# A change to a kernel

A Trainium2 kernel in raw Bass. Each change is traced through the code before it is run; then its result is given, and at the end why.

## The inputs

From the reference program:

~~~python
kernel_name = 'mk_vit_tower_d2_tok_img768_r4_23af67'
~~~

The reference program's inputs, by name, type and shape:

~~~text
x: float32 [32, 3, 112, 112]
L0_tok_W: float32 [192, 768]
L0_attn_fwd_W_in: float32 [768, 192]
L0_attn_fwd_conv_w: float32 [384, 4]
L0_attn_fwd_conv_b: float32 [384]
L0_attn_fwd_W_x: float32 [44, 384]
L0_attn_fwd_W_dt: float32 [384, 12]
L0_attn_fwd_b_dt: float32 [384]
L0_attn_fwd_A_log: float32 [384, 16]
L0_attn_fwd_D: float32 [384]
L0_attn_fwd_W_out: float32 [192, 384]
L0_attn_bwd_W_in: float32 [768, 192]
L0_attn_bwd_conv_w: float32 [384, 4]
L0_attn_bwd_conv_b: float32 [384]
L0_attn_bwd_W_x: float32 [44, 384]
L0_attn_bwd_W_dt: float32 [384, 12]
L0_attn_bwd_b_dt: float32 [384]
L0_attn_bwd_A_log: float32 [384, 16]
L0_attn_bwd_D: float32 [384]
L0_attn_bwd_W_out: float32 [192, 384]
L0_attn_ln_g: float32 [192]
L0_attn_ln_b: float32 [192]
L0_ffn_phi: float32 [192, 64, 1]
L0_ffn_scale: float32 [1]
L0_ffn_w1: float32 [64, 192, 768]
L0_ffn_b1: float32 [64, 768]
L0_ffn_w2: float32 [64, 768, 192]
L0_ffn_b2: float32 [64, 192]
L1_attn_ln1_w: float32 [192]
L1_attn_ln1_b: float32 [192]
L1_attn_ln2_w: float32 [192]
L1_attn_ln2_b: float32 [192]
L1_attn_decay: float32 [192]
L1_attn_first: float32 [192]
L1_attn_Wk_a: float32 [192, 192]
L1_attn_Wv_a: float32 [192, 192]
L1_attn_Wr_a: float32 [192, 192]
L1_attn_Wo_a: float32 [192, 192]
L1_attn_Wk_f: float32 [768, 192]
L1_attn_Wv_f: float32 [192, 768]
L1_attn_Wr_f: float32 [192, 192]
L1_ffn_ln1_g: float32 [192]
L1_ffn_ln1_b: float32 [192]
L1_ffn_in_w: float32 [576, 192]
L1_ffn_in_b: float32 [576]
L1_ffn_out_w: float32 [192, 192]
L1_ffn_out_b: float32 [192]
L1_ffn_mlp_w1: float32 [192, 768]
L1_ffn_mlp_b1: float32 [768]
L1_ffn_mlp_w2: float32 [768, 192]
L1_ffn_mlp_b2: float32 [192]
L1_ffn_ln2_g: float32 [192]
L1_ffn_ln2_b: float32 [192]
L1_ffn_gate_w: float32 [4, 192]
L1_ffn_gate_b: float32 [4]
L1_ffn_exp_w1: float32 [4, 192, 768]
L1_ffn_exp_b1: float32 [4, 768]
L1_ffn_exp_w2: float32 [4, 768, 192]
L1_ffn_exp_b2: float32 [4, 192]
~~~

## The kernel

This version passes the check below. Parts that the changes do not touch are left out, as marked.

~~~python
from contextlib import ExitStack
import numpy as np
import concourse.bass as bass
from concourse import mybir
F32 = mybir.dt.float32
BF16 = mybir.dt.bfloat16
I32 = mybir.dt.int32
ALU = mybir.AluOpType
ACT = mybir.ActivationFunctionType
AX = mybir.AxisListType
IMAGES, TOKENS, D = 32, 49, 192
T = IMAGES * TOKENS
TILE = 2 * TOKENS
NT = T // TILE
NQ, TQ = 4, 4
QT = TQ * TILE
CH = D // 2
PATCH_CHUNKS = 6
DI, NS, RANK, TAPS = 384, 16, 12, 4
HALF = T // 2
HI = IMAGES // 2
GROUPS = 6
UNITS = GROUPS * NS
SLOTS = 5
PAD = TOKENS + TAPS - 1
NE, HID = 64, 768
EG = 4
HEADS, HD = 12, 16
PAIR = 64 + TOKENS
NX = 4
HC = HID // 128
LN_EPS = 1e-5
ATANH = (2.00000001, 0.66666322, 0.40024595, 0.27965158, 0.28157778)
RSQRT_MAGIC = float(0x5F3759DF)
MIX_CONST = 9
RW_LOADS = 11
class Stage:
    def __init__(self, filled, taken, after=None):
        self.filled, self.taken, self.after = filled, taken, after
        self.banks, self.takers = [], []
        self.before = []
    def fill(self, pe, i):
        for stage, j in self.before[i]:
            stage.wait_taken(pe, j)
    def counted(self, who=None):
        if self.after is None:
            return 0
        n = len(self.after.takers) if who is None else self.after.takers.count(who)
        return self.after.counted(who) + n
    def wait_filled(self, eng, i):
        eng.wait_ge(self.filled, self.counted() + i + 1)
    def wait_taken(self, eng, i):
        who = self.takers[i]
        eng.wait_ge(self.taken[who], self.counted(who) + self.takers[:i + 1].count(who))
class Steps:
    def __init__(self, eng, done):
        self.eng, self.done, self.n = eng, done, 0
    def step(self, ins):
        ins.then_inc(self.done, 1)
        self.n += 1
        return self.n
    def wait(self):
        if self.n:
            self.eng.wait_ge(self.done, self.n)
    def then(self, ins):
        self.step(ins)
        self.wait()
def build_tower(nc, a, out):
    ctx = ExitStack()
    with ctx:
        def sem(name):
            return ctx.enter_context(nc.semaphore(name))
        def sb(name, shape, dt=F32):
            return ctx.enter_context(nc.sbuf_tensor(name, shape, dt))
        h = sb("h", [TILE, NT, D])
        ident = sb("ident", [128, 128])
        ones = sb("ones", [1, 128])
# ... lines 78 to 85 left out
        ARENA = 49400
        arena = sb("arena", [128, ARENA])
        psum = [ctx.enter_context(nc.psum_tensor(f"ps{k}", [128, 1024], F32)) for k in range(4)]
        class Region:
            def __init__(self, at=0):
                self.at = at
            def take(self, parts, shape, dt=F32):
                n = int(np.prod(shape)) // (1 if dt == F32 else 2)
                view = arena[0:parts, self.at:self.at + n]
                self.at += n
                assert self.at <= ARENA, self.at
                if dt != F32:
                    view = view.bitcast(dt)
                if len(shape) == 2:
                    view = view.rearrange("p (a b) -> p a b", b=shape[1])
                elif len(shape) == 3:
                    view = view.rearrange("p (a b c) -> p a b c", b=shape[1], c=shape[2])
                return view
        def bank(k, parts=128, lo=0, hi=512, p0=0):
            return psum[k // 2][p0:parts, (k % 2) * 512 + lo:(k % 2) * 512 + hi]
        def two(k, parts, n, p0=0):
            return psum[k // 2][p0:parts, 0:n]
        R = Region()
# ... lines 109 to 141 left out
        R = Region()
# ... lines 143 to 167 left out
        SEG = IMAGES + HI
        W = SEG * TOKENS
        R = Region()
# ... lines 171 to 190 left out
        R = Region()
        R.at = rw_end - 9 * HALF - 5 * W - 6 * (W + 2)
# ... lines 193 to 195 left out
        gate = R.take(TILE, [2, D])
        R = Region(x1_end)
        x5two = R.take(CH + 1, [2, 2 * T])
        x5 = R.take(TILE, [NT, D])
        xb_ = R.take(TILE, [NT, D])
        x5T = R.take(CH + 1, [2, T])
        in_w = R.take(CH + 1, [2, 3 * D])
        o_w = R.take(CH + 1, [2, D])
        aff5 = R.take(CH, [4, 2])
        mlp1 = [R.take(CH + 1, [2, HID]) for _ in range(2)]
        mlp2 = [R.take(128, [HC, D]) for _ in range(2)]
        mlp2b = [R.take(TILE, [D]) for _ in range(2)]
        gate_w = R.take(CH + 1, [2, NX])
        top = R.at
        hid = [R.take(128, [HC, T]) for _ in range(2)]
        glog = R.take(TILE, [NT, NX])
        gcmp = R.take(TILE, [NT, NX])
        grank = R.take(TILE, [NT, NX])
        comb = R.take(TILE, [NT, NX])
        gm = R.take(TILE, [NT])
        R = Region(top)
# ... lines 217 to 229 left out
        last_user = [None] * 8
        def stage(name, *engines):
            return Stage(sem(f"{name}_filled"), {e: sem(f"{name}_taken_{e}") for e in engines})
        def use(s, banks, taker):
            prior = [last_user[b] for b in banks if last_user[b] is not None]
            s.before.append(list(dict.fromkeys(prior)))
            s.banks.append(banks)
            s.takers.append(taker)
            for b in banks:
                last_user[b] = (s, len(s.banks) - 1)
        def items(name, n, taker, at=0, of=8, after=None):
            s = stage(name, taker) if after is None else Stage(after.filled, after.taken, after)
            for i in range(n):
                use(s, [at + i % of], taker)
            return s
# ... lines 245 to 254 left out
        NG = NE // EG
# ... lines 256 to 283 left out
        s_pv, s_cx, s_ow = stage("ctx", "dve"), stage("ctxT", "act"), stage("attno", "dve")
# ... lines 285 to 293 left out
                    else:
                        use(s, [small % 2], taker)
                        small += 1
        s_mT = items("mlpT", 8, "act", after=s_x5T)
        s_m1, s_m2 = [items("mlp1", 24, "act")], [items("mlp2", NT, "dve")]
        s_xmT = items("xmT", 8, "act", after=s_mT)
        s_gl = items("gate", 1, "dve")
        for e in range(NX):
            s_m1.append(items("mlp1", 24, "act", after=s_m1[e]))
            s_m2.append(items("mlp2", NT, "dve", after=s_m2[e]))
        loaded = {k: sem(f"loaded_{k}") for k in (
            "tok_w", "p0", "p1", "p2", "p3", "m0", "m1", "alog0", "alog1", "d0", "d1", "wout0", "wout1", "gb", "soft", "w1e0", "w1e1", "w2e0", "w2e1",
            "rw", "rwB", "tb", "mlpw0", "mlpw1")}
# ... lines 307 to 342 left out
        xm_ready = sem("xm_ready")
        h_plus = sem("h_plus")
        out_done = sem("out_done")
        block = ctx.enter_context(nc.Block())
        def cols(i):
            return slice(i * TILE, (i + 1) * TILE)
        def quarter(q):
            return slice(q * QT, (q + 1) * QT)
        def gq(buf, c, q):
            return buf[:, (q // 2) * 3 + c, (q % 2) * QT:(q % 2 + 1) * QT]
        def y_bank(g):
            return 6 if g % 3 == 1 else 4
        QH = HID // 2
        EXPS = 7
        KVR = [(w, p, s) for p in range(3) for w in range(3) for s in range(2)]
        def take_xs(eng, i):
            grp, c = divmod(i, 2)
            s_xs.wait_filled(eng, i)
            src = bank(s_xs.banks[i][0], CH, 0, 512).rearrange("p (i n) -> p i n", n=NE)
            dst = xsT[0:CH, c, :, 8 * grp:8 * grp + 8].rearrange("p n i -> p i n")
            eng.tensor_copy(dst, src).then_inc(s_xs.taken["dve"], 1)
        PIECES = ((0, 0, HI), (1, HI, IMAGES), (2, IMAGES, SEG))
        @block.sync
        def _(sp):
            def load(key, dst, src):
                sp.dma_start(dst, src).then_inc(loaded[key], 16)
            load("tok_w", w_tok, a["tok_w"])
            for q in range(NQ):
                load(f"p{q}", patches[:, :, quarter(q)], a["patches"][:, :, quarter(q)])
            def load_mamba(r):
                p = ("fwd", "bwd")[r]
                load(f"m{r}", w_in, a[f"{p}_w_in"])
                load(f"m{r}", taps, a[f"{p}_conv_w"])
                load(f"m{r}", conv_b, a[f"{p}_conv_b"])
                load(f"m{r}", dt_b, a[f"{p}_b_dt"])
                for k in range(3):
                    load(f"m{r}", w_x[:, :, 32 * k:32 * k + 32], a[f"{p}_w_bc"])
                load(f"m{r}", w_x[:, :, 96:108], a[f"{p}_w_dtr"])
                load(f"m{r}", w_dt[96:108, :], a[f"{p}_w_dt"])
# ... lines 382 to 430 left out
            s_vf.wait_taken(sp, NT - 1)
            sp.wait_ge(h_plus, NT)
            load("tb", in_w[0:CH], a["in_w"])
            load("tb", in_w[CH:CH + 1, 1, :], a["in_b"])
            load("tb", o_w[0:CH], a["out_w"])
            load("tb", o_w[CH:CH + 1, 1, :], a["out_b"])
            load("tb", gate_w[0:CH], a["gate_w"])
            load("tb", gate_w[CH:CH + 1, 1, :], a["gate_b"])
            load("tb", aff5[:, 0, :], a["t_ln1_g"])
            load("tb", aff5[:, 1, :], a["t_ln1_b"])
            load("tb", aff5[:, 2, :], a["t_ln2_g"])
            load("tb", aff5[:, 3, :], a["t_ln2_b"])
            for e in range(NX + 1):
                if e >= 2:
                    s_m1[e - 2].wait_filled(sp, 23)
                    s_m2[e - 2].wait_taken(sp, NT - 1)
                b, key = e % 2, f"mlpw{e % 2}"
                load(key, mlp1[b][0:CH], a[f"mlp_w1_{e}"])
                load(key, mlp1[b][CH:CH + 1, 1, :], a[f"mlp_b1_{e}"])
                load(key, mlp2[b], a[f"mlp_w2_{e}"])
                load(key, mlp2b[b], a[f"mlp_b2_{e}"].partition_broadcast(TILE))
            for i in range(NT):
                s_m2[NX].wait_taken(sp, i)
                sp.dma_start(out[:, i, :], h[:, i, :]).then_inc(out_done, 16)
            sp.wait_ge(out_done, 16 * NT)
        @block.gpsimd
        def _(pool):
# ... lines 458 to 461 left out
            own.step(pool.memset(two_p[:, :], 2.0))
            pool.memset(ones[:, :], 1.0).then_inc(const_ready, 1)
            own.then(pool.memset(sel, 0.0))
            for k in range(3):
# ... lines 466 to 471 left out
            def du_of(r, c):
                pool.wait_ge(dt_ready, r * 3 + c + 1)
                pool.tensor_tensor(du[:, c:GROUPS:3, :], dt[:, c:GROUPS:3, :], xconv[:, c:GROUPS:3, :],
                                   ALU.mult).then_inc(du_ready, 1)
            for r in range(2):
# ... lines 477 to 490 left out
                for n in range(UNITS):
# ... lines 492 to 495 left out
                    pool.tensor_tensor(hbuf[:, u % SLOTS, :], hbuf[:, u % SLOTS, :], c_all[:, n % NS, :],
                                       ALU.mult).then_inc(times_c, 1)
            pool.wait_ge(loaded["gb"], 32)
            for i in range(NT):
                pool.tensor_tensor(hb[:, i, :], h[:, i, :], b_row, ALU.add).then_inc(hb_ready, 1)
# ... lines 501 to 564 left out
        def _(act):
            own = Steps(act, act_steps)
            def copy_out(s, i, dst, src, func=ACT.Copy, **kw):
                s.wait_filled(act, i)
                act.activation(dst, src, func, **kw).then_inc(s.taken["act"], 1)
# ... lines 570 to 574 left out
            for r in range(2):
# ... lines 576 to 615 left out
                for n in range(UNITS):
# ... lines 617 to 624 left out
                    if g % 3 == 0:
                        act.wait_ge(c_filled, (r * 2 + g // 3) * NS + j + 1)
                        if g == 3:
                            act.wait_ge(times_c, r * UNITS + 2 * NS + j + 1)
                        act.activation(c_all[:, j, :], two(6, 128, HALF), ACT.Copy).then_inc(c_ready, 1)
            for c in range(2):
                copy_out(s_phi, c, phin[:, c, :], bank(s_phi.banks[c][0], CH, 0, NE))
# ... lines 632 to 644 left out
            def expert_out(g):
                if g >= 2:
                    act.wait_ge(ys_stored[g % 2], 16 * 8 * (g // 2))
                copy_out(s_y2, g, ys[:, g % 2, :], bank(s_y2.banks[g][0], 128, 0, D))
                s_y2.wait_taken(act, g)
                for j in range(EG):
                    for par in range(2):
                        e = par * NE + EG * g + j
                        act.dma_start(ysN[e:e + 1, :, :], ys[32 * j + par:32 * j + 32:2, g % 2, :])\
                            .then_inc(ys_stored[g % 2], 16)
# ... lines 655 to 664 left out
            expert_out(NG - 1)
            act.wait_ge(loaded["rw"], 16 * 11)
            for i in range(8):
                q, c = divmod(i, 2)
# ... lines 669 to 683 left out
            for i in range(NT):
                copy_out(s_rf, i, sig[:, i, :], bank(s_rf.banks[i][0], TILE, 0, D), ACT.Sigmoid)
            for i in range(24):
                if i >= 4:
                    act.wait_ge(kf_ready, i - 3)
                copy_out(s_kf, i, relu_b[:, i % 4, :], bank(s_kf.banks[i][0], 128, 0, QT), ACT.Relu)
            act.wait_ge(loaded["tb"], 16 * 10)
            for i in range(8):
                q, c = divmod(i, 2)
                src = bank(s_x5T.banks[i][0], CH, 0, QT)
                s_x5T.wait_filled(act, i)
                act.activation(x5two[0:CH, c, 2 * q * QT:2 * (q + 1) * QT]
                               .rearrange("p (i o l) -> p i o l", o=2, l=TOKENS),
# ... lines 697 to 705 left out
            def probs(i):
                s_sc.wait_taken(act, i)
                act.activation(prob[:, i % 2], prob[:, i % 2], ACT.Exp, scale=HD ** -0.5)\
                    .then_inc(sexp, 1)
            def probs_t(i):
                if i >= 4:
                    s_pv.wait_filled(act, i - 4)
                copy_out(s_pT, i, probT[:, 6 * (i % 4):6 * (i % 4) + 6, :].rearrange("p (b g) q -> p b g q", b=2),
                         psum[3][0:TILE, :].rearrange("p (b n) -> p b n", b=2)[:, :, 0:3 * PAIR]
                         .rearrange("p b (g q) -> p b g q", q=PAIR))
            def ctx_t(i):
                v = bank(s_cx.banks[i][0], CH, 0, 2 * 128).rearrange("p (c j q) -> p c j q", c=2, j=2)
                copy_out(s_cx, i, ctxT[0:CH, :, cols(i)].rearrange("p c (j l) -> p c j l", j=2),
                         v[:, :, :, 0:TOKENS])
            for i in range(NT + 3):
                if i < NT:
                    probs(i)
                if 1 <= i <= NT:
                    probs_t(i - 1)
                if i >= 3:
                    ctx_t(i - 3)
            for i in range(8):
                q, c = divmod(i, 2)
                copy_out(s_mT, i, x5T[0:CH, c, quarter(q)], bank(s_mT.banks[i][0], CH, 0, QT))
            def hidden(e):
                s = s_m1[e]
                for i in range(24):
                    q, m = divmod(i, 6)
                    if e >= 2 and m == 0:
                        s_m2[e - 2].wait_filled(act, 4 * q + 3)
                    copy_out(s, i, hid[e % 2][:, m, quarter(q)], bank(s.banks[i][0], 128, 0, QT),
                             ACT.Gelu)
            hidden(0)
            for i in range(8):
                q, c = divmod(i, 2)
                copy_out(s_xmT, i, x5T[0:CH, c, quarter(q)], bank(s_xmT.banks[i][0], CH, 0, QT),
                         ACT.Identity, bias=aff5[:, 3, c:c + 1], scale=aff5[:, 2, c:c + 1])
            act.wait_ge(comb_sub, 1)
            act.activation(comb, comb, ACT.Exp).then_inc(comb_exp, 1)
            for e in range(1, NX + 1):
                hidden(e)
        @block.vector
        def _(dve):
            own = Steps(dve, dve_steps)
            TS, TT, STT = dve.tensor_scalar, dve.tensor_tensor, dve.scalar_tensor_tensor
            def rsqrt(dst, x, tmp):
                own.then(TS(dst.bitcast(I32), x.bitcast(I32), 1, None, ALU.logical_shift_right))
                own.then(TS(dst.bitcast(I32), dst.bitcast(I32), -1.0, RSQRT_MAGIC, ALU.mult, ALU.add))
                for _ in range(3):
                    own.then(STT(tmp, x, -0.5, dst, ALU.mult, ALU.mult))
                    own.then(TT(tmp, tmp, dst, ALU.mult))
                    own.then(STT(dst, tmp, 1.5, dst, ALU.add, ALU.mult))
            def norm_stats(src, k, ready):
                ks = slice(8 * k, 8 * k + 8)
                own.wait()
                for t in range(8):
                    ready(8 * k + t)
                    own.step(dve.bn_stats(stats[:, t, :], src[:, 8 * k + t, :]))
                own.wait()
                for t in range(8):
                    own.step(dve.bn_aggr(mv[:, 8 * k + t, :], stats[:, t, :]))
                own.wait()
                own.then(TS(lnv[:, ks], mv[:, ks, 1], LN_EPS, None, ALU.add))
                rsqrt(rstd[:, ks], lnv[:, ks], lnw[:, ks])
            def normalise(dst, src, i, factor):
                return TS(dst[:, i, :], src[:, i, :], mv[:, i, 0:1], factor[:, i:i + 1],
                          ALU.subtract, ALU.mult)
            def twice_normed(src, once, again, ready, signal):
                for k in range(2):
                    ks = slice(8 * k, 8 * k + 8)
                    norm_stats(src, k, ready)
                    own.then(TT(sc1[:, ks], mv[:, ks, 1], rstd[:, ks], ALU.mult))
                    own.then(TT(sc1[:, ks], sc1[:, ks], rstd[:, ks], ALU.mult))
                    own.then(TS(sc1[:, ks], sc1[:, ks], LN_EPS, None, ALU.add))
                    rsqrt(sc2[:, ks], sc1[:, ks], lnw[:, ks])
                    own.then(TT(sc2[:, ks], sc2[:, ks], rstd[:, ks], ALU.mult))
                    for i in range(8 * k, 8 * k + 8):
                        own.step(normalise(once, src, i, rstd))
                        normalise(again, src, i, sc2).then_inc(signal, 1)
            for k in range(2):
                norm_stats(h, k, lambda i: s_tok.wait_taken(dve, i))
                for i in range(8 * k, 8 * k + 8):
                    normalise(xh, h, i, rstd).then_inc(xh_ready, 1)
            for r in range(2):
# ... lines 790 to 796 left out
                own.wait()
                dve.wait_ge(loaded[f"m{r}"], 16 * 9)
                for q in range(NQ):
                    s_xz[r].wait_taken(dve, 6 * q + 2)
# ... lines 801 to 819 left out
                def split_bc():
                    for q in range(NQ):
                        ps = bank(s_xp[r].banks[q][0], 108, 0, QT)
                        qs = quarter(q)
                        own.then(dve.tensor_copy(bc[:, qs], ps[0:96]))
                        TT(res[0:64, q % 2, :], ps[0:64], bc[0:64, qs], ALU.subtract)\
                            .then_inc(s_xp[r].taken["dve"], 1)
                        s_xp[r].wait_taken(dve, q)
                        own.then(dve.tensor_copy(bc[0:64, qs], res[0:64, q % 2, :]))
                        TT(bc[0:32, qs], res[0:32, q % 2, :], bc[0:32, qs], ALU.subtract)\
                            .then_inc(bc_ready, 1)
                def step_size(c):
                    if c == 2:
                        dve.wait_ge(dt_ready, 3 * r + 1)
                    for q in range(NQ):
                        i = 4 * c + q
                        s_dt[r].wait_filled(dve, i)
                        TS(soft_y[:, c % 2, quarter(q)], bank(s_dt[r].banks[i][0], 128, 0, QT),
                           dt_b[:, c:c + 1], None, ALU.add).then_inc(s_dt[r].taken["dve"], 1)
                    s_dt[r].wait_taken(dve, 4 * c + 3)
                    STT(soft_e[:, c % 2, :], soft_y[:, c % 2, :], -1.0, soft_y[:, c % 2, :],
                        ALU.mult, ALU.min).then_inc(abs_done, 1)
                def inputs_of_scan(c):
                    s_c, sq_c, w_c = soft_e[:, c % 2, :], soft_r[:, c % 2, :], soft_w[:, c % 2, :]
                    dve.wait_ge(w_ready, r * 3 + c + 1)
                    for k in (3, 2, 1):
                        own.then(STT(w_c, w_c, ATANH[k], sq_c, ALU.add, ALU.mult))
                    own.then(STT(w_c, w_c, ATANH[0], s_c, ALU.add, ALU.mult))
                    y2, l2 = (v[:, c % 2, :].rearrange("p (h t) -> p h t", h=2) for v in (soft_y, soft_w))
                    STT(dt[:, c:GROUPS:3, :], y2, 0.0, l2, ALU.max, ALU.add).then_inc(dt_ready, 1)
# ... lines 850 to 856 left out
                def times_B(n):
                    u = r * UNITS + n
                    dve.wait_ge(b_filled, u + 1)
                    if u >= SLOTS:
                        dve.wait_ge(summed, u - SLOTS + 1)
                    TT(hbuf[:, u % SLOTS, :], two(2 * (u % 2), 128, HALF), du[:, n // NS, :],
                       ALU.mult).then_inc(times_b, 1)
                def scan(n):
                    u = r * UNITS + n
                    way = slice(None, None, 1 if r == 0 else -1)
                    dve.wait_ge(times_b, u + 1)
                    dve.wait_ge(dA_ready, u + 1)
                    dve.tensor_tensor_scan(hbuf[:, u % SLOTS, :][:, way], dA[:, u % 2, :][:, way],
                                           hbuf[:, u % SLOTS, :][:, way], 0.0,
                                           ALU.mult, ALU.add).then_inc(scanned, 1)
                def gate_output(g):
                    dve.wait_ge(loaded[f"d{r}"], 16)
                    dve.wait_ge(summed, r * UNITS + NS * (g + 1))
                    STT(xconv[:, g, :], xconv[:, g, :], d_skip[:, g % 3:g % 3 + 1], two(y_bank(g), 128, HALF),
                        ALU.mult, ALU.add).then_inc(y_taken, 1)
                    dve.wait_ge(y_taken, r * GROUPS + g + 1)
                    TT(zs[:, g, :], zs[:, g, :], xconv[:, g, :], ALU.mult).then_inc(gated, 1)
# ... lines 879 to 993 left out
                def way(v, r):
                    return v[:, ::1 if r == 0 else -1]
# ... lines 996 to 1055 left out
            for i in range(NT):
# ... lines 1057 to 1059 left out
                own.then(TT(gate[:, i % 2, :], bank(s_vf.banks[i][0], TILE, 0, D), sig[:, i, :], ALU.mult))
                TT(x1[:, i, :], x1[:, i, :], gate[:, i % 2, :], ALU.add).then_inc(s_vf.taken["dve"], 1)
            twice_normed(h, x5, xb_, lambda i: dve.wait_ge(h_plus, i + 1), x5_ready)
            dve.wait_ge(const_ready, MIX_CONST + 2)
            def values(i):
                s_vb.wait_filled(dve, i)
                if i >= 4:
                    s_pv.wait_filled(dve, i - 4)
                vm = vmask.rearrange("p h d -> p (h d)").unsqueeze(1).broadcast_to([TILE, 2, D])
                TT(vblk[:, 2 * (i % 4):2 * (i % 4) + 2, :],
                   bank(s_vb.banks[i][0], TILE, 0, 2 * D).rearrange("p (j n) -> p j n", j=2), vm,
                   ALU.mult).then_inc(s_vb.taken["dve"], 1)
            def heads(v):
                return v.rearrange("p (b h) l -> p b h l", b=2)
            def less_max(i):
# ... lines 1075 to 1081 left out
                for b in range(2):
                    ins = TT(prob[:, i % 2, 6 * b:6 * b + 6, :], ps[:, b],
                             mx[:, b].unsqueeze(2).broadcast_to([PAIR, 6, TOKENS]), ALU.subtract)
                    if b == 0:
                        own.step(ins)
                ins.then_inc(s_sc.taken["dve"], 1)
            def sums(i):
                dve.wait_ge(sexp, i + 1)
                own.then(dve.tensor_reduce(ssum[:, i % 2, :], prob[:, i % 2], AX.X, ALU.add))
                own.then(dve.reciprocal(rsum[:, i % 2, :], ssum[:, i % 2, :]))
            def context(i):
                s_pv.wait_filled(dve, i)
                if i >= 2:
                    s_cx.wait_filled(dve, i - 2)
                TT(ctxv[:, i % 2, :].rearrange("p (h d) -> p h d", d=HD),
                   bank(s_pv.banks[i][0], PAIR, 0, D).rearrange("p (h d) -> p h d", d=HD),
                   rsum[:, i % 2, :].unsqueeze(2).broadcast_to([PAIR, HEADS, HD]), ALU.mult)\
                    .then_inc(s_pv.taken["dve"], 1)
            def add_out(s, i):
                s.wait_filled(dve, i)
                TT(x5[:, i, :], x5[:, i, :], bank(s.banks[i][0], TILE, 0, D), ALU.add)\
                    .then_inc(s.taken["dve"], 1)
            own.wait()
            for i in range(NT + 4):
# ... lines 1106 to 1108 left out
                if 2 <= i < NT + 2:
                    context(i - 2)
                if 1 <= i <= NT:
                    sums(i - 1)
                if i >= 4:
                    add_out(s_ow, i - 4)
            dve.wait_ge(loaded["mlpw0"], 16 * 4)
            for i in range(NT):
                s_mT.wait_filled(dve, 2 * (i // TQ) + 1)
                own.step(TT(x5[:, i, :], x5[:, i, :], mlp2b[0], ALU.add))
            own.wait()
            for i in range(NT):
                add_out(s_m2[0], i)
            for k in range(2):
                norm_stats(x5, k, lambda i: s_m2[0].wait_taken(dve, i))
                for i in range(8 * k, 8 * k + 8):
                    normalise(xb_, x5, i, rstd).then_inc(xm_ready, 1)
            s_gl.wait_filled(dve, 0)
            dve.tensor_copy(glog.rearrange("p t e -> p (t e)"), bank(s_gl.banks[0][0], TILE, 0, NT * NX))\
                .then_inc(s_gl.taken["dve"], 1)
            own.step(dve.memset(grank, 0.0))
            s_gl.wait_taken(dve, 0)
            own.wait()
            for f in range(NX):
                first = glog[:, :, f:f + 1]
                if f < NX - 1:
# ... lines 1135 to 1143 left out
            own.then(dve.tensor_reduce(gm, glog, AX.X, ALU.max))
            TT(comb, glog, gm.unsqueeze(2).broadcast_to([TILE, NT, NX]), ALU.subtract).then_inc(comb_sub, 1)
            dve.wait_ge(comb_exp, 1)
            own.then(TT(comb, comb, grank, ALU.mult))
            own.then(dve.tensor_reduce(gm, comb, AX.X, ALU.add))
            own.then(dve.reciprocal(gm, gm))
            own.then(TT(comb, comb, gm.unsqueeze(2).broadcast_to([TILE, NT, NX]), ALU.mult))
            for e in range(1, NX + 1):
                dve.wait_ge(loaded[f"mlpw{e % 2}"], 16 * 4 * (e // 2 + 1))
                for i in range(NT):
                    if e == 1:
                        dve.wait_ge(h_plus, NT + i + 1)
                    else:
                        s_m2[e - 1].wait_taken(dve, i)
                    own.step(STT(h[:, i, :], mlp2b[e % 2], comb[:, i, e - 1:e], h[:, i, :],
                                 ALU.mult, ALU.add))
                own.wait()
                for i in range(NT):
                    s_m2[e].wait_filled(dve, i)
                    STT(h[:, i, :], bank(s_m2[e].banks[i][0], TILE, 0, D), comb[:, i, e - 1:e],
                        h[:, i, :], ALU.mult, ALU.add).then_inc(s_m2[e].taken["dve"], 1)
        @block.tensor
        def _(pe):
            def mm(dst, lhsT, rhs, first, last):
                return pe.matmul(dst, lhsT, rhs, start=first, stop=last)
            def transposed(s, src, ready, parts=CH, chunk=lambda c: slice(c * CH, (c + 1) * CH)):
                for i in range(8):
                    q, c = divmod(i, 2)
                    s.fill(pe, i)
                    for t in range(TQ):
                        ready(4 * q + t)
                        ins = pe.transpose(bank(s.banks[i][0], parts, t * TILE, (t + 1) * TILE),
                                           src[:, 4 * q + t, chunk(c)], ident[0:TILE, 0:TILE])
                    ins.then_inc(s.filled, 1)
            def hidden_layer(s, w, src, rows, ready):
                for i in range(24):
                    q, m = divmod(i, 6)
                    if m == 0:
                        ready(q)
                    s.fill(pe, i)
                    for c in range(2):
                        k = rows[c]
                        ins = mm(bank(s.banks[i][0], 128, 0, QT), w[0:k, c, 128 * m:128 * m + 128],
                                 src[0:k, c, quarter(q)], c == 0, c == 1)
                    ins.then_inc(s.filled, 1)
            def output_layer(s, src, w, ready):
                for i in range(NT):
                    ready(i)
                    s.fill(pe, i)
                    dst = bank(s.banks[i][0], TILE, 0, D)
                    for m in range(HC):
                        ins = mm(dst, src[:, m, cols(i)], w[:, m, :], m == 0, m == HC - 1)
                    ins.then_inc(s.filled, 1)
            pe.wait_ge(loaded["tok_w"], 16)
            for i in range(NT):
                pe.wait_ge(loaded[f"p{i // TQ}"], 16)
                s_tok.fill(pe, i)
                for c in range(PATCH_CHUNKS):
# ... lines 1202 to 1204 left out
            pe.wait_ge(const_ready, 3)
            transposed(s_xhT, xh, lambda i: pe.wait_ge(xh_ready, i + 1))
            for r in range(2):
                pe.wait_ge(loaded[f"m{r}"], 16 * 9)
                for i in range(24):
                    q, m = divmod(i, 6)
# ... lines 1211 to 1231 left out
                def spread(k, row, half, signal):
                    for lo, hi in ((0, 512), (512, HALF)):
                        ins = mm(psum[k // 2][:, lo:hi], sel[:, row, :],
                                 bc[:, half * HALF + lo:half * HALF + hi], True, True)
                    ins.then_inc(signal, 1)
                def add_state(n):
                    u, j = r * UNITS + n, n % NS
                    pe.wait_ge(times_c, u + 1)
                    g = n // NS
                    if j == 0 and y_bank(g) == 6:
                        pe.wait_ge(c_ready, (r * 2 + g // 3 + 1) * NS)
                    elif j == 0 and g > 0:
                        last = max(k for k in range(g) if y_bank(k) == 4)
                        pe.wait_ge(y_taken, r * GROUPS + last + 1)
                    for lo, hi in ((0, 512), (512, HALF)):
                        ins = mm(psum[y_bank(g) // 2][:, lo:hi], ident[:, :], hbuf[:, u % SLOTS, lo:hi], j == 0, j == NS - 1)
                    ins.then_inc(summed, 1)
# ... lines 1249 to 1328 left out
            def expert_turn(g):
                for k in range(2):
                    i = 2 * g + k
                    s_h1.wait_taken(pe, 2 * g + 1)
                    s_hT.fill(pe, i)
                    for m in range(3):
                        ins = pe.transpose(bank(s_hT.banks[i][0], 128, 128 * m, 128 * m + 128),
                                           hid_e[:, g % 2, 3 * k + m:HID:HC], ident[:, :])
                    ins.then_inc(s_hT.filled, 1)
# ... lines 1338 to 1360 left out
            for i in range(NT):
                s_cT.wait_taken(pe, i)
                s_mix.fill(pe, i)
                mm(bank(s_mix.banks[i][0], TILE, 0, D), cT[:, i, :], ysN[:, i, :], True, True)\
                    .then_inc(s_mix.filled, 1)
            transposed(s_xaT, xa, lambda i: pe.wait_ge(xa_ready, i + 1))
            pe.wait_ge(loaded["rw"], 16 * RW_LOADS)
            for i in range(18):
                w, p, part = KVR[i]
# ... lines 1370 to 1382 left out
                ins.then_inc(s_kvr.filled, 1)
            pe.wait_ge(loaded["rwB"], 16 * 6)
            pe.wait_ge(ry_ready, 3)
            for i in range(NT):
# ... lines 1387 to 1391 left out
                mm(dst, sr[64 * half:64 * half + 64, at:at + TILE], w_oB[64 * half:64 * half + 64, :],
                   False, True).then_inc(s_wo4.filled, 1)
            transposed(s_xbT, xa, lambda i: pe.wait_ge(xb_ready, i + 1))
            for i in range(NT):
                s_xbT.wait_taken(pe, 2 * (i // TQ) + 1)
                s_rf.fill(pe, i)
                for c in range(2):
                    ins = mm(bank(s_rf.banks[i][0], TILE, 0, D), xaT[:, c, cols(i)], w_rf[:, c, :],
                             c == 0, c == 1)
                ins.then_inc(s_rf.filled, 1)
            hidden_layer(s_kf, w_kf, xaT, (CH, CH), lambda q: None)
            output_layer(s_vf, kf, w_vf, lambda i: pe.wait_ge(kf_ready, 6 * (i // TQ) + 6))
            transposed(s_x5T, xb_, lambda i: pe.wait_ge(x5_ready, i + 1))
            pe.wait_ge(loaded["tb"], 16 * 10)
            pe.wait_ge(const_ready, MIX_CONST + 2)
            for i in range(16):
                q, which, c = i // 4, i // 2 % 2, i % 2
                s_x5T.wait_taken(pe, 2 * q + 1)
                s_qk.fill(pe, i)
                for k in range(2):
# ... lines 1412 to 1416 left out
            def value_rows(i):
                s_vb.fill(pe, i)
                for j in range(2):
                    at = (2 * i + j) * TILE
                    for k in range(2):
                        rows = CH + k
                        ins = mm(bank(s_vb.banks[i][0], TILE, j * D, (j + 1) * D),
                                 x5two[0:rows, k, at:at + TILE],
                                 in_w[0:rows, k, 2 * D:3 * D], k == 0, k == 1)
                ins.then_inc(s_vb.filled, 1)
            def score_rows(i):
                s_sc.fill(pe, i)
                pe.wait_ge(kblk_ready, 4 * i + 4)
                for j in range(2):
                    at = (2 * i + j) * TOKENS
                    width = 64 if j == 0 else TOKENS
                    for c in range(2):
                        ins = mm(bank(2 + 2 * (i % 2) + c, 64 * j + width, 0, 6 * TOKENS, 64 * j),
                                 qT[:, c, at:at + width], kblk[:, 4 * (i % 2) + 2 * j + c, :], True, True)
                ins.then_inc(s_sc.filled, 1)
            def prob_turn(i):
                pe.wait_ge(sexp, i + 1)
                s_pT.fill(pe, i)
                for g in range(6):
                    ins = pe.transpose(bank(6 + g // 3, TILE, g % 3 * PAIR, (g % 3 + 1) * PAIR),
                                       prob[:, i % 2, 2 * g:2 * g + 2, :].rearrange("p h l -> p (h l)"),
                                       ident[0:PAIR, 0:PAIR])
                ins.then_inc(s_pT.filled, 1)
            def context_rows(i):
                s_pv.fill(pe, i)
                s_pT.wait_taken(pe, i)
                s_vb.wait_taken(pe, i)
                for j in range(2):
                    width = 64 if j == 0 else TOKENS
                    for g in range(6):
                        ins = mm(bank(s_pv.banks[i][0], 64 * j + width, 32 * g, 32 * g + 32, 64 * j),
                                 probT[:, 6 * (i % 4) + g, 64 * j:64 * j + width],
                                 vblk[:, 2 * (i % 4) + j, 32 * g:32 * g + 32], True, True)
                ins.then_inc(s_pv.filled, 1)
            def context_turn(i):
                s_cx.fill(pe, i)
                s_pv.wait_taken(pe, i)
                for c in range(2):
                    ins = pe.transpose(bank(s_cx.banks[i][0], CH, 128 * c, 128 * c + PAIR),
                                       ctxv[:, i % 2, c * CH:(c + 1) * CH], ident[0:PAIR, 0:PAIR])
                ins.then_inc(s_cx.filled, 1)
            def attention_out(i):
                s_ow.fill(pe, i)
                s_cx.wait_taken(pe, i)
                for k in range(2):
                    ins = mm(bank(s_ow.banks[i][0], TILE, 0, D), ctxT[0:CH + k, k, cols(i)],
                             o_w[0:CH + k, k, :], k == 0, k == 1)
                ins.then_inc(s_ow.filled, 1)
            for i in range(NT + 4):
                if i < NT:
# ... lines 1472 to 1475 left out
                if 2 <= i < NT + 2:
                    context_rows(i - 2)
                if 3 <= i < NT + 3:
                    context_turn(i - 3)
                if i >= 4:
                    attention_out(i - 4)
            transposed(s_mT, x5, lambda i: s_ow.wait_taken(pe, i))
            def mlp(e, turned):
                b = e % 2
                pe.wait_ge(loaded[f"mlpw{b}"], 16 * 4 * (e // 2 + 1))
                hidden_layer(s_m1[e], mlp1[b], x5T, (CH, CH + 1),
                             lambda q: turned.wait_taken(pe, 2 * q + 1))
                output_layer(s_m2[e], hid[b], mlp2[b],
                             lambda i: s_m1[e].wait_taken(pe, 6 * (i // TQ) + 5))
            mlp(0, s_mT)
            transposed(s_xmT, xb_, lambda i: pe.wait_ge(xm_ready, i + 1))
            s_gl.fill(pe, 0)
            for i in range(NT):
                s_xmT.wait_taken(pe, 2 * (i // TQ) + 1)
                for k in range(2):
                    ins = mm(bank(s_gl.banks[0][0], TILE, NX * i, NX * i + NX), x5T[0:CH + k, k, cols(i)],
                             gate_w[0:CH + k, k, :], k == 0, k == 1)
            ins.then_inc(s_gl.filled, 1)
            for e in range(1, NX + 1):
                mlp(e, s_xmT)
def chunked(w, n):
    k, m = w.shape
    return w.reshape(n, k // n, m).transpose(1, 0, 2)
def laid_out(p):
# ... lines 1505 to 1531 left out
    for k in ("ln1_w", "ln1_b", "ln2_w", "ln2_b"):
        o[f"r_{k}"] = q[k].reshape(2, CH).T
    o["decay"], o["first"] = q["decay"].reshape(D, 1), q["first"].reshape(D, 1)
    q = {k: p[f"L1_ffn_{k}"] for k in
         ("ln1_g", "ln1_b", "in_w", "in_b", "out_w", "out_b", "mlp_w1", "mlp_b1", "mlp_w2", "mlp_b2",
          "ln2_g", "ln2_b", "gate_w", "gate_b", "exp_w1", "exp_b1", "exp_w2", "exp_b2")}
    for k in ("ln1_g", "ln1_b", "ln2_g", "ln2_b"):
        o[f"t_{k}"] = q[k].reshape(2, CH).T
    o["in_w"], o["in_b"] = chunked(q["in_w"].T, 2), q["in_b"].reshape(1, -1)
    o["out_w"], o["out_b"] = chunked(q["out_w"].T, 2), q["out_b"].reshape(1, -1)
    o["gate_w"], o["gate_b"] = chunked(q["gate_w"].T, 2), q["gate_b"].reshape(1, -1)
    for e in range(NX + 1):
        w1, b1, w2, b2 = ((q[f"mlp_{k}"] for k in ("w1", "b1", "w2", "b2")) if e == 0 else
                          (q[f"exp_{k}"][e - 1] for k in ("w1", "b1", "w2", "b2")))
        o[f"mlp_w1_{e}"], o[f"mlp_b1_{e}"] = chunked(w1, 2), b1.reshape(1, -1)
        o[f"mlp_w2_{e}"], o[f"mlp_b2_{e}"] = chunked(w2, HC), b2
    return {k: np.ascontiguousarray(v) for k, v in o.items()}
def kernel(**inputs):
    import concourse.bacc as bacc
    from concourse.bass_utils import run_bass_kernel_spmd
    arrays = laid_out({k: np.asarray(v) for k, v in inputs.items()})
    nc = bacc.Bacc("TRN2", target_bir_lowering=False, num_devices=1)
    aps = {k: nc.dram_tensor(f"in_{k}", v.shape, mybir.dt.from_np(v.dtype), kind="ExternalInput").ap()
           for k, v in arrays.items()}
    out = nc.dram_tensor("out", (TILE, NT, D), F32, kind="ExternalOutput").ap()
    build_tower(nc, aps, out)
    r = run_bass_kernel_spmd(nc, [{f"in_{k}": v for k, v in arrays.items()}], core_ids=[0])
    got = r.results[0]["out"]
    return np.ascontiguousarray(got.transpose(1, 0, 2)).reshape(IMAGES, TOKENS, D)
~~~

## The check

Each version is built for the chip and then run in the instruction-level simulator with its race detector on. The run must end, and the outputs must be finite and agree with the reference within bounds. A version can fail by a data race, a semaphore race, a deadlock, NaN or inf, wrong values, a read of memory that it has not written, or a refusal by the build. The simulator fills memory that was never written with NaN and refuses most reads of bytes that still belong to an earlier tile. The race detector takes semaphore waits and drains, with what follows from them, as order. Queue order serves between TensorE's matmuls and transposes, except in the row-tile case below; on another engine it does not order a compute instruction's write after an earlier compute instruction's read, whatever the distance. It also counts as data races, when nothing orders them, two engines on one PSUM bank and 32-partition quadrant, reads included; two matmuls from different row tiles of one tiling mode into one bank and quadrant; and two Pool instructions in which different Q7 cores both read or both write the same 16 partitions, the cores being counted from each operand's start partition. A wait on an engine's compute instruction covers its earlier compute instructions. Most reads of SBUF or PSUM bytes last written under another tensor's name are refused, padding included.

## Change 1, to the kernel above

~~~diff
--- before.py
+++ after.py
@@ -34,6 +34,8 @@
 RSQRT_MAGIC = float(0x5F3759DF)
 MIX_CONST = 9
 RW_LOADS = 11
+TB_LOADS = 11
+MLP_LOADS = 6
 class Stage:
     def __init__(self, filled, taken, after=None):
         self.filled, self.taken, self.after = filled, taken, after
@@ -201,11 +203,16 @@
         x5T = R.take(CH + 1, [2, T])
         in_w = R.take(CH + 1, [2, 3 * D])
         o_w = R.take(CH + 1, [2, D])
-        aff5 = R.take(CH, [4, 2])
-        mlp1 = [R.take(CH + 1, [2, HID]) for _ in range(2)]
+        aff5 = R.take(CH, [2, 2])
+        aff_m = R.take(128, [2, 2])
+        xmA = R.take(128, [T])
+        xmB = R.take(128, [HALF])
+        mlp1 = [R.take(128, [2, HID]) for _ in range(2)]
+        mlp1b = [R.take(128, [HC]) for _ in range(2)]
         mlp2 = [R.take(128, [HC, D]) for _ in range(2)]
         mlp2b = [R.take(TILE, [D]) for _ in range(2)]
-        gate_w = R.take(CH + 1, [2, NX])
+        gate_w = R.take(128, [2, NX])
+        gate_b = R.take(1, [NX])
         top = R.at
         hid = [R.take(128, [HC, T]) for _ in range(2)]
         glog = R.take(TILE, [NT, NX])
@@ -352,6 +359,15 @@
             return buf[:, (q // 2) * 3 + c, (q % 2) * QT:(q % 2 + 1) * QT]
         def y_bank(g):
             return 6 if g % 3 == 1 else 4
+        def turned(i):
+            h, c, k = i // 4, i // 2 % 2, i % 2
+            if c == 0:
+                return xmA[:, quarter(2 * h + k)]
+            return xmB[64 * k:64 * k + 64, h * QT:(h + 1) * QT]
+        def turning(s, i):
+            k = i % 2
+            return bank(s.banks[i][0], 128, 0, QT) if i // 2 % 2 == 0 else                 bank(s.banks[i][0], 64 * k + 64, 0, QT, 64 * k)
+        WIDE = [(h, m, k) for h in range(2) for m in range(HC) for k in range(2)]
         QH = HID // 2
         EXPS = 7
         KVR = [(w, p, s) for p in range(3) for w in range(3) for s in range(2)]
@@ -434,19 +450,22 @@
             load("tb", in_w[CH:CH + 1, 1, :], a["in_b"])
             load("tb", o_w[0:CH], a["out_w"])
             load("tb", o_w[CH:CH + 1, 1, :], a["out_b"])
-            load("tb", gate_w[0:CH], a["gate_w"])
-            load("tb", gate_w[CH:CH + 1, 1, :], a["gate_b"])
+            load("tb", gate_w[:, 0, :], a["gate_w"][0:128, :])
+            load("tb", gate_w[0:64, 1, :], a["gate_w"][128:D, :])
+            load("tb", gate_w[64:128, 1, :], a["gate_w"][128:D, :])
+            load("tb", gate_b, a["gate_b"])
             load("tb", aff5[:, 0, :], a["t_ln1_g"])
             load("tb", aff5[:, 1, :], a["t_ln1_b"])
-            load("tb", aff5[:, 2, :], a["t_ln2_g"])
-            load("tb", aff5[:, 3, :], a["t_ln2_b"])
+            load("tb", aff_m, a["t_ln2"])
             for e in range(NX + 1):
                 if e >= 2:
                     s_m1[e - 2].wait_filled(sp, 23)
                     s_m2[e - 2].wait_taken(sp, NT - 1)
                 b, key = e % 2, f"mlpw{e % 2}"
-                load(key, mlp1[b][0:CH], a[f"mlp_w1_{e}"])
-                load(key, mlp1[b][CH:CH + 1, 1, :], a[f"mlp_b1_{e}"])
+                load(key, mlp1[b][:, 0, :], a[f"mlp_w1_{e}"][0:128, :])
+                load(key, mlp1[b][0:64, 1, :], a[f"mlp_w1_{e}"][128:D, :])
+                load(key, mlp1[b][64:128, 1, :], a[f"mlp_w1_{e}"][128:D, :])
+                load(key, mlp1b[b], a[f"mlp_b1_{e}"])
                 load(key, mlp2[b], a[f"mlp_w2_{e}"])
                 load(key, mlp2b[b], a[f"mlp_b2_{e}"].partition_broadcast(TILE))
             for i in range(NT):
@@ -687,7 +706,7 @@
                 if i >= 4:
                     act.wait_ge(kf_ready, i - 3)
                 copy_out(s_kf, i, relu_b[:, i % 4, :], bank(s_kf.banks[i][0], 128, 0, QT), ACT.Relu)
-            act.wait_ge(loaded["tb"], 16 * 10)
+            act.wait_ge(loaded["tb"], 16 * TB_LOADS)
             for i in range(8):
                 q, c = divmod(i, 2)
                 src = bank(s_x5T.banks[i][0], CH, 0, QT)
@@ -725,21 +744,21 @@
                 if i >= 3:
                     ctx_t(i - 3)
             for i in range(8):
-                q, c = divmod(i, 2)
-                copy_out(s_mT, i, x5T[0:CH, c, quarter(q)], bank(s_mT.banks[i][0], CH, 0, QT))
+                copy_out(s_mT, i, turned(i), turning(s_mT, i))
             def hidden(e):
                 s = s_m1[e]
+                act.wait_ge(loaded[f"mlpw{e % 2}"], 16 * MLP_LOADS * (e // 2 + 1))
                 for i in range(24):
-                    q, m = divmod(i, 6)
-                    if e >= 2 and m == 0:
-                        s_m2[e - 2].wait_filled(act, 4 * q + 3)
-                    copy_out(s, i, hid[e % 2][:, m, quarter(q)], bank(s.banks[i][0], 128, 0, QT),
-                             ACT.Gelu)
+                    h, m, k = WIDE[i]
+                    if e >= 2 and m == 0 and k == 0:
+                        s_m2[e - 2].wait_filled(act, 8 * h + 7)
+                    copy_out(s, i, hid[e % 2][:, m, quarter(2 * h + k)], bank(s.banks[i][0], 128, 0, QT),
+                             ACT.Gelu, bias=mlp1b[e % 2][:, m:m + 1])
             hidden(0)
             for i in range(8):
-                q, c = divmod(i, 2)
-                copy_out(s_xmT, i, x5T[0:CH, c, quarter(q)], bank(s_xmT.banks[i][0], CH, 0, QT),
-                         ACT.Identity, bias=aff5[:, 3, c:c + 1], scale=aff5[:, 2, c:c + 1])
+                c, rows = i // 2 % 2, slice(64 * (i % 2), 64 * (i % 2) + 64) if i // 2 % 2 else slice(0, 128)
+                copy_out(s_xmT, i, turned(i), turning(s_xmT, i),
+                         ACT.Identity, bias=aff_m[rows, 1, c:c + 1], scale=aff_m[rows, 0, c:c + 1])
             act.wait_ge(comb_sub, 1)
             act.activation(comb, comb, ACT.Exp).then_inc(comb_exp, 1)
             for e in range(1, NX + 1):
@@ -1112,9 +1131,9 @@
                     sums(i - 1)
                 if i >= 4:
                     add_out(s_ow, i - 4)
-            dve.wait_ge(loaded["mlpw0"], 16 * 4)
-            for i in range(NT):
-                s_mT.wait_filled(dve, 2 * (i // TQ) + 1)
+            dve.wait_ge(loaded["mlpw0"], 16 * MLP_LOADS)
+            for i in range(NT):
+                s_mT.wait_filled(dve, 4 * (i // 8) + 3)
                 own.step(TT(x5[:, i, :], x5[:, i, :], mlp2b[0], ALU.add))
             own.wait()
             for i in range(NT):
@@ -1149,7 +1168,7 @@
             own.then(dve.reciprocal(gm, gm))
             own.then(TT(comb, comb, gm.unsqueeze(2).broadcast_to([TILE, NT, NX]), ALU.mult))
             for e in range(1, NX + 1):
-                dve.wait_ge(loaded[f"mlpw{e % 2}"], 16 * 4 * (e // 2 + 1))
+                dve.wait_ge(loaded[f"mlpw{e % 2}"], 16 * MLP_LOADS * (e // 2 + 1))
                 for i in range(NT):
                     if e == 1:
                         dve.wait_ge(h_plus, NT + i + 1)
@@ -1402,7 +1421,7 @@
             hidden_layer(s_kf, w_kf, xaT, (CH, CH), lambda q: None)
             output_layer(s_vf, kf, w_vf, lambda i: pe.wait_ge(kf_ready, 6 * (i // TQ) + 6))
             transposed(s_x5T, xb_, lambda i: pe.wait_ge(x5_ready, i + 1))
-            pe.wait_ge(loaded["tb"], 16 * 10)
+            pe.wait_ge(loaded["tb"], 16 * TB_LOADS)
             pe.wait_ge(const_ready, MIX_CONST + 2)
             for i in range(16):
                 q, which, c = i // 4, i // 2 % 2, i % 2
@@ -1479,22 +1498,49 @@
                     context_turn(i - 3)
                 if i >= 4:
                     attention_out(i - 4)
-            transposed(s_mT, x5, lambda i: s_ow.wait_taken(pe, i))
-            def mlp(e, turned):
+            def packed(s, src, ready):
+                flat = src.rearrange("p t n -> p (t n)")
+                for i in range(8):
+                    h, c, k = i // 4, i // 2 % 2, i % 2
+                    s.fill(pe, i)
+                    for t in range(TQ):
+                        at = 8 * h + TQ * k + t
+                        ready(at + 1 if c == 1 and k == 0 else at)
+                        lo = at * D + (0 if c == 0 else 128 if k == 0 else 64)
+                        ins = pe.transpose(bank(s.banks[i][0], 128, t * TILE, (t + 1) * TILE),
+                                           flat[:, lo:lo + 128], ident[0:TILE, 0:TILE])
+                    ins.then_inc(s.filled, 1)
+            packed(s_mT, x5, lambda i: s_ow.wait_taken(pe, i))
+            def mlp(e, turns):
                 b = e % 2
-                pe.wait_ge(loaded[f"mlpw{b}"], 16 * 4 * (e // 2 + 1))
-                hidden_layer(s_m1[e], mlp1[b], x5T, (CH, CH + 1),
-                             lambda q: turned.wait_taken(pe, 2 * q + 1))
+                pe.wait_ge(loaded[f"mlpw{b}"], 16 * MLP_LOADS * (e // 2 + 1))
+                s = s_m1[e]
+                for h in range(2):
+                    turns.wait_taken(pe, 4 * h + 3)
+                    for m in range(0, HC, 2):
+                        first = 12 * h + 2 * m
+                        for i in range(first, first + 4):
+                            s.fill(pe, i)
+                            mm(bank(s.banks[i][0], 128, 0, QT), mlp1[b][:, 0, 128 * WIDE[i][1]:128 * WIDE[i][1] + 128],
+                               xmA[:, quarter(2 * h + WIDE[i][2])], True, False)
+                        for i in range(first, first + 4):
+                            p0 = 64 * WIDE[i][2]
+                            mm(bank(s.banks[i][0], 128, 0, QT),
+                               mlp1[b][p0:p0 + 64, 1, 128 * WIDE[i][1]:128 * WIDE[i][1] + 128],
+                               xmB[p0:p0 + 64, h * QT:(h + 1) * QT], False, True).then_inc(s.filled, 1)
                 output_layer(s_m2[e], hid[b], mlp2[b],
-                             lambda i: s_m1[e].wait_taken(pe, 6 * (i // TQ) + 5))
+                             lambda i: s.wait_taken(pe, 12 * (i // 8) + 11))
             mlp(0, s_mT)
-            transposed(s_xmT, xb_, lambda i: pe.wait_ge(xm_ready, i + 1))
+            packed(s_xmT, xb_, lambda i: pe.wait_ge(xm_ready, i + 1))
             s_gl.fill(pe, 0)
             for i in range(NT):
-                s_xmT.wait_taken(pe, 2 * (i // TQ) + 1)
-                for k in range(2):
-                    ins = mm(bank(s_gl.banks[0][0], TILE, NX * i, NX * i + NX), x5T[0:CH + k, k, cols(i)],
-                             gate_w[0:CH + k, k, :], k == 0, k == 1)
+                s_xmT.wait_taken(pe, 4 * (i // 8) + 3)
+                dst = bank(s_gl.banks[0][0], TILE, NX * i, NX * i + NX)
+                p0 = 64 * (i // TQ % 2)
+                at = i // 8 * QT + i % TQ * TILE
+                mm(dst, xmA[:, cols(i)], gate_w[:, 0, :], True, False)
+                mm(dst, xmB[p0:p0 + 64, at:at + TILE], gate_w[p0:p0 + 64, 1, :], False, False)
+                ins = mm(dst, ones[0:1, 0:TILE], gate_b, False, True)
             ins.then_inc(s_gl.filled, 1)
             for e in range(1, NX + 1):
                 mlp(e, s_xmT)
@@ -1535,15 +1581,16 @@
     q = {k: p[f"L1_ffn_{k}"] for k in
          ("ln1_g", "ln1_b", "in_w", "in_b", "out_w", "out_b", "mlp_w1", "mlp_b1", "mlp_w2", "mlp_b2",
           "ln2_g", "ln2_b", "gate_w", "gate_b", "exp_w1", "exp_b1", "exp_w2", "exp_b2")}
-    for k in ("ln1_g", "ln1_b", "ln2_g", "ln2_b"):
+    for k in ("ln1_g", "ln1_b"):
         o[f"t_{k}"] = q[k].reshape(2, CH).T
+    o["t_ln2"] = np.stack([np.stack([q[k][0:128], np.tile(q[k][128:D], 2)], 1) for k in ("ln2_g", "ln2_b")], 1)
     o["in_w"], o["in_b"] = chunked(q["in_w"].T, 2), q["in_b"].reshape(1, -1)
     o["out_w"], o["out_b"] = chunked(q["out_w"].T, 2), q["out_b"].reshape(1, -1)
-    o["gate_w"], o["gate_b"] = chunked(q["gate_w"].T, 2), q["gate_b"].reshape(1, -1)
+    o["gate_w"], o["gate_b"] = q["gate_w"].T, q["gate_b"].reshape(1, -1)
     for e in range(NX + 1):
         w1, b1, w2, b2 = ((q[f"mlp_{k}"] for k in ("w1", "b1", "w2", "b2")) if e == 0 else
                           (q[f"exp_{k}"][e - 1] for k in ("w1", "b1", "w2", "b2")))
-        o[f"mlp_w1_{e}"], o[f"mlp_b1_{e}"] = chunked(w1, 2), b1.reshape(1, -1)
+        o[f"mlp_w1_{e}"], o[f"mlp_b1_{e}"] = w1, b1.reshape(HC, 128).T
         o[f"mlp_w2_{e}"], o[f"mlp_b2_{e}"] = chunked(w2, HC), b2
     return {k: np.ascontiguousarray(v) for k, v in o.items()}
 def kernel(**inputs):
~~~

### Trace

1. The diff in order.
 - Constants `TB_LOADS = 11` and `MLP_LOADS = 6`.
 - Arena: `aff5` shrinks. `aff_m`, `xmA` [128, 1568], `xmB` [128, 784], `mlp1b` and `gate_b` are new. `mlp1` and `gate_w` get 128 rows. `top` moves.
 - Helpers `turned`, `turning`, `WIDE`.
 - Sync: loads for `tb` and `mlpw0/1`.
 - ACT: the `tb` wait, the mT and xmT copies, and `hidden` with a bias pointer and a load wait.
 - DVE: load counts, and the fill index before the x5 bias add.
 - PE: `packed`, `mlp` and the gate loop.
 - Host: `t_ln2`, `gate_w`, `mlp_w1`, `mlp_b1`.

2. Load counts. For `tb`: in_w 2, out_w 2, gate 4, aff5 2, aff_m 1, so 11. ACT and PE both wait for 176. Per expert: w1 in three pieces, b1, w2, b2, so 6. Key `mlpw0` serves e=0,2,4 and the waits are 96, 192, 288. `mlpw1` serves e=1,3 with 96, 192. Each wait needs every increment issued up to then. The next load on a key is issued only after `s_m2[e - 2].wait_taken(sp, NT - 1)`, so no later load can fill an earlier count.

3. Space. From `x1_end` to `top`, in floats: 6272 + 3072 + 3072 + 3136 + 1152 + 384 + 4 + 4 + 1568 + 784 + 3072 + 12 + 2304 + 384 + 8 + 4 = 25232. `hid` adds 18816 and the gate buffers 272, giving 44320. With ARENA 49400, this holds if `x1_end` is at most 5080. That value and the sizes on `Region(top)` are in left-out lines, so the total cannot be formed. Growth is 2368 floats. This stays a small open risk.

4. Moved bytes: could a prefetch land on live RWKV data? The sync loads follow `s_vf.wait_taken(sp, NT - 1)` and `h_plus` ≥ NT, so the kf matmuls and the gate reads are over. `hid` and the attention buffers both start at `top`, so their relation is unchanged. Setup memsets of the attention buffers are in left-out lines and are not judged.

5. `packed`, first trips. i=0: h=0, c=0, k=0, tiles 0–3, `lo = at*192`, features 0..127. i=2: c=1, k=0, `lo = at*192 + 128`, so partitions 0–63 get features 128..191 and 64–127 get the next tile's first 64. i=3: k=1, `lo = at*192 + 64`, tiles 4–7, partitions 64–127 get 128..191. `turning` reads partitions 0–63 for k=0 and 64–127 for k=1, which are exactly the wanted rows.

6. Does the overhanging read in i=2 pass an unready or absent tile? `ready(at + 1 ...)` covers it. Its largest tile is 4 for h=0 and 12 for h=1 (i=6), within 16. i=7 ends at 15*192 + 192 = 3072, the end of the row. DVE changes x5 tiles 0–7 only after `s_mT.wait_filled(dve, 3)` and tiles 8–15 after index 7. No h=1 transpose touches tiles 0–7, and a wait on a PE transpose covers PE's earlier ones, so this is ordered.

7. Destinations. `turned` fills xmA quarters 0..3 over i=0,1,4,5. It fills xmB rows 0–63 and 64–127, columns 0–391 over i=2,3 and 392–783 over i=6,7. Every byte is written. The second fill (s_xmT) overwrites what mlp(0) reads. Each ACT copy waits for a transpose that PE issues after those matmuls, which closes it.

8. `t_ln2` stacks to [128, 2 (g,b), 2 (c)]. `aff_m[rows, 0, c]` is the scale and `[rows, 1, c]` the bias. The upper 64 channels are tiled twice, so rows 64–127 agree. Input, output and pointers all start at partition 64 for k=1, or all at 0.

9. `mlp`. WIDE[i] gives i = 12h + 2m + k. First trip: items 0..3 start with K=128 into banks 0..3, then K=64 matmuls at rows 0, 64, 0, 64 close them. Could two row tiles of the 64-row mode share a bank? Banks are i % 8 and k = i % 2, so even banks see only rows 0 and odd banks only rows 64. The next user waits in `s.fill`. Middle trip: first=8 waits for takes 0..3, all filled earlier. Last: first=20, items 20..23 in banks 4..7. Four open groups lie in four banks, so `first_mm` clears none of another's bits (the Trainium skill, PSUM page).

10. Do the `filled` increments from row tiles 0 and 64 keep order? The Trainium skill's TensorE page states that matmuls start and end in program order, even packed ones. ACT's wait for i+1 therefore means item i.

11. Waits on takes. `turns.wait_taken(pe, 4h+3)` covers both quarters and both xmB halves of h. `output_layer` for tiles 0–7 waits for take 11, and for 8–15 for 23, which is all m of those quarters. `hidden(e)` for e ≥ 2 waits for output fill 8h+7 before overwriting quarters 2h and 2h+1. Its later k=1 write is covered too.

12. `mlp1b` is read by ACT and overwritten two experts later. ACT take 23, then the PE output layer, then the DVE take of tile 15, then sync: a full chain. ACT waits for the load itself before the first read. `b1.reshape(HC, 128).T` puts channel 128m+p at [p, m], matching `w[:, 128m:]`.

13. Gate loop, one bank for all 16 tiles. i=0: K=128 start, K=64 rows 0–63, K=1 with ones. The group closes before the next start, on other columns. i=4: K=64 uses rows 64–127. Does that conflict with i=3's K=64 at rows 0–63 in the same bank and quadrants? They are two row tiles of one mode. Between them stand i=3's K=1 matmul and i=4's K=128 matmul, which uses all rows and is of another mode, so it shares rows with both and queue order links i=3 → K=128 → i=4. The same separates 7/8 and 11/12. The K=1 matmul after a rows-64 matmul is of a smaller mode, not the same one. This closes if the detector honours that chain.

14. Gate operands: `ones` is set by Pool before the const waits that PE passes. `gate_b` is [1, 4] and loaded. `gate_w` halves match p0. tile 5 reads xmB rows 64–127 at column 98, where tile 5 was turned (k=1, t=1). Tile 15: 392 + 294 = 686..783, in range.

15. Deadlock: PE does mlp(0), packed xm, gate, mlp(1). ACT does hidden(0), the xmT copies, comb exp, hidden(1). DVE adds the bias after fills 3 and 7, then takes s_m2[0]. The orders match. ACT's new load wait has its load issued behind conditions that PE and DVE have met by then.

16. Nothing found fails. The riskiest new access is the gate's K=64 matmul changing from rows 0 to rows 64 in one bank, closed by `mm(dst, xmA[:, cols(i)], gate_w[:, 0, :], True, False)` between them. Left over are that bank's treatment, a race if it is not honoured, and the unseen arena total. The forecast is a pass.

Verdict before the run: it passes the check (chance of passing: 79 in 100).

### Result

The version failed with a data race.

~~~text
PsumBankConflict: PSUM bank conflict (core 0): PE WRITE(ps0) and the earlier PE WRITE(ps0) both use PSUM bank 0, partitions 0-31, and nothing orders them: the earlier instruction is PE instruction #3301 and engine PE is only synchronized with PE instructions through #3274. PSUM collision: two Tensor Engine matmuls from different row tiles (stationary operands at SBUF partitions 0 and 64, tiling mode 64x128) write the same PSUM bank quadrant (partitions 0-97 and 0-97) without ordering. The PE array runs different row tiles of one tiling mode concurrently; on trn2 this is NRT error 1004 (PSUM_COLLISION) at 4 or more fp32 columns per matmul and silently wrong sums at 1-2 columns.
Prior Instruction I-11866 :  PE Matmult out=[dt.float32@ps0_set+12:[[1024, 98], [1, 4]]] in=[dt.float32@arena_set+28296:[[49400, 64], [1, 4]], dt.float32@arena_set+22030:[[49400, 64], [1, 98]]] start_tensor_calc=False stop_tensor_calc=False tile_size=(64, 128) tile_position=(0, 0) 
Current Instruction I-11870 :  PE Matmult out=[dt.float32@ps0_set+16:[[1024, 98], [1, 4]]] in=[dt.float32@arena_set+3189896:[[49400, 64], [1, 4]], dt.float32@arena_set+3183336:[[49400, 64], [1, 98]]] start_tensor_calc=False stop_tensor_calc=False tile_size=(64, 128) tile_position=(64, 0) 
~~~

## Trying a fix

Step 13 raised this pair: gate tile 3 at `ps0_set+12`, rows 0, and tile 4 at `ps0_set+16`, rows 64, in bank 0, mode 64x128. The intervening K=128 matmul does not order them. Zero-padded K=128 weights remove the gate's 64-row tiles.

~~~diff
--- before.py
+++ after.py
@@ -35,5 +35,5 @@
 MIX_CONST = 9
 RW_LOADS = 11
-TB_LOADS = 11
+TB_LOADS = 9
 MLP_LOADS = 6
 class Stage:
@@ -212,5 +212,5 @@
         mlp2 = [R.take(128, [HC, D]) for _ in range(2)]
         mlp2b = [R.take(TILE, [D]) for _ in range(2)]
-        gate_w = R.take(128, [2, NX])
+        gate_w = R.take(128, [3, NX])
         gate_b = R.take(1, [NX])
         top = R.at
@@ -451,7 +451,5 @@
             load("tb", o_w[0:CH], a["out_w"])
             load("tb", o_w[CH:CH + 1, 1, :], a["out_b"])
-            load("tb", gate_w[:, 0, :], a["gate_w"][0:128, :])
-            load("tb", gate_w[0:64, 1, :], a["gate_w"][128:D, :])
-            load("tb", gate_w[64:128, 1, :], a["gate_w"][128:D, :])
+            load("tb", gate_w, a["gate_w"])
             load("tb", gate_b, a["gate_b"])
             load("tb", aff5[:, 0, :], a["t_ln1_g"])
@@ -1537,8 +1535,7 @@
                 s_xmT.wait_taken(pe, 4 * (i // 8) + 3)
                 dst = bank(s_gl.banks[0][0], TILE, NX * i, NX * i + NX)
-                p0 = 64 * (i // TQ % 2)
                 at = i // 8 * QT + i % TQ * TILE
                 mm(dst, xmA[:, cols(i)], gate_w[:, 0, :], True, False)
-                mm(dst, xmB[p0:p0 + 64, at:at + TILE], gate_w[p0:p0 + 64, 1, :], False, False)
+                mm(dst, xmB[:, at:at + TILE], gate_w[:, 1 + i // TQ % 2, :], False, False)
                 ins = mm(dst, ones[0:1, 0:TILE], gate_b, False, True)
             ins.then_inc(s_gl.filled, 1)
@@ -1587,5 +1584,7 @@
     o["in_w"], o["in_b"] = chunked(q["in_w"].T, 2), q["in_b"].reshape(1, -1)
     o["out_w"], o["out_b"] = chunked(q["out_w"].T, 2), q["out_b"].reshape(1, -1)
-    o["gate_w"], o["gate_b"] = q["gate_w"].T, q["gate_b"].reshape(1, -1)
+    o["gate_w"] = np.stack([q["gate_w"].T[0:128], np.pad(q["gate_w"].T[128:D], ((0, 64), (0, 0))),
+                            np.pad(q["gate_w"].T[128:D], ((64, 0), (0, 0)))], 1)
+    o["gate_b"] = q["gate_b"].reshape(1, -1)
     for e in range(NX + 1):
         w1, b1, w2, b2 = ((q[f"mlp_{k}"] for k in ("w1", "b1", "w2", "b2")) if e == 0 else
~~~

Both feature matmuls of a gate tile now use all 128 rows, and the bias matmul stays at row 0, so the gate has no 64-row tiles left. Zero weights cancel the other half, which the take at 4h+3 has already covered. The `tb` loads fall from 11 to 9. The arena grows by 4 floats, with the left-out attention total unknown. In `mlp`, bank parity keeps the row tiles apart. A later hidden fault is the main risk. Chance of passing: 87 in 100.

The patched version passed the check.

The pass confirms that, with every gate feature matmul on all 128 rows, the bank conflict is gone and the 4 added floats fit. The patch cures the fault: the two row tiles no longer exist in that bank, and no wait was added. It was not run on a chip. It gives up the 64-row form for the gate only; `mlp` keeps its row tiles, parted by bank parity, and needs no mending.

## Why change 1 failed

The rule that decides the case is in the check: two matmuls from different row tiles of one tiling mode, writing one PSUM bank and quadrant, need order, and queue order does not serve across row tiles. The Trainium skill's PSUM page agrees. Before the change the gate used `x5T[0:CH + k, k, cols(i)]`, 96 or 97 rows from partition 0, so it had no second row tile.

Harm on a chip is unclear: such a collision is measured hardware behaviour at 4 columns, the width used here, but whether the full-array matmul between the two separates them was not run.

The trace in hindsight. Step 13 went wrong. It found the exact pair, then closed it with "queue order links i=3 → K=128 → i=4", adding "if the detector honours that chain". Step 16 rested the pass on that condition. No printed rule grants such a chain: the bank rule names two matmuls of one tiling mode without exempting pairs that have another mode between them. The only wait inside the loop, `s_xmT.wait_taken(pe, 4 * (i // 8) + 3)`, covers nothing from the gate loop, which could be read before the run.

Step 9 did apply the bank rule: even banks get rows 0 and odd banks rows 64. The same test on the gate's single bank would have failed it. Step 3's sums, 25232, 44320 and 5080, recount correctly.

To carry over. When partial-K matmuls of one tiling mode use different row tiles, check that each PSUM bank and 32-partition quadrant is written from only one of those tiles, or that a semaphore wait or an explicit drain covers the earlier matmul. Do not count a full-array or K=1 matmul queued between them as that order.
